# TensorE hand-over from the attention windows to the expert phase: the wait before the warm-up matmuls, and the warm-up matmuls themselves

A Trainium2 kernel in raw Bass, reviewed for correctness before it was run.

## The reference

~~~python
import numpy as np
import jax
import jax.numpy as jnp
def _softmax(x, axis=-1):
    return jax.nn.softmax(x, axis=axis)
def _gelu(x):
    return jax.nn.gelu(x, approximate=True)
def _silu(x):
    return jax.nn.silu(x)
def _sigmoid(x):
    return jax.nn.sigmoid(x)
def _layernorm(x, axis=-1, eps=1e-05):
    m = jnp.mean(x, axis=axis, keepdims=True)
    v = jnp.var(x, axis=axis, keepdims=True)
    return (x - m) / jnp.sqrt(v + eps)
def _scatter_add(tgt, idx, src, axis=0):
    return tgt.at[idx].add(src)
def _segment_sum(src, seg, n):
    return jax.ops.segment_sum(src, seg, n)
kernel_name = 'mk_vit_tower_postln_d1_tok_img256_r4_6442ec'
def setup_inputs(seed: int=0):
    np.random.seed(seed)
    _w = jnp.asarray
    def _rec_inputs():
        import jax
        import jax.numpy as jnp
        _rk = jax.random.key(seed)
        x = -0.000395706 + 0.999959 * jax.random.normal(jax.random.fold_in(_rk, 1), (32, 1, 224, 224), jnp.float32)
        return x
    x = _rec_inputs()
    def _L0_tok_setup():
        import jax, jax.numpy as jnp
        import numpy as np
        IMAGE_SIZE = 224
        PATCH_SIZE = 7
        EMBED_DIM = 64
        NUM_PATCHES = (IMAGE_SIZE // PATCH_SIZE) ** 2
        PATCH_DIM = PATCH_SIZE ** 2
        key = jax.random.key(seed)
        kx, kw, kb, kp = jax.random.split(key, 4)
        x = jax.random.normal(kx, (64, 1, IMAGE_SIZE, IMAGE_SIZE), dtype=jnp.float32)
        bound = 1.0 / np.sqrt(PATCH_DIM)
        W = jax.random.uniform(kw, (EMBED_DIM, PATCH_DIM), minval=-bound, maxval=bound, dtype=jnp.float32)
        b = jax.random.uniform(kb, (EMBED_DIM,), minval=-bound, maxval=bound, dtype=jnp.float32)
        pos = jax.random.uniform(kp, (1, NUM_PATCHES, EMBED_DIM), dtype=jnp.float32)
        return {'x': x, 'W': W, 'b': b, 'pos': pos}
    _L0_tok_all = _L0_tok_setup()
    _L0_tok_in = {k: v for k, v in _L0_tok_all.items() if k in ('W', 'b', 'pos')}
    del _L0_tok_all
    def _L0_attn_setup():
        import jax, jax.numpy as jnp
        import numpy as np
        import math
        B, S, D = (4, 1024, 64)
        key = jax.random.key(seed)
        ks = jax.random.split(key, 9)
        s = 1.0 / math.sqrt(D)
        return {'src': jax.random.normal(ks[0], (B, S, D), dtype=jnp.float32), 'Wq': jax.random.normal(ks[1], (D, D), dtype=jnp.float32) * s, 'bq': jax.random.normal(ks[2], (D,), dtype=jnp.float32) * s, 'Wk': jax.random.normal(ks[3], (D, D), dtype=jnp.float32) * s, 'bk': jax.random.normal(ks[4], (D,), dtype=jnp.float32) * s, 'Wv': jax.random.normal(ks[5], (D, D), dtype=jnp.float32) * s, 'bv': jax.random.normal(ks[6], (D,), dtype=jnp.float32) * s, 'Wo': jax.random.normal(ks[7], (D, D), dtype=jnp.float32) * s, 'bo': jax.random.normal(ks[8], (D,), dtype=jnp.float32) * s}
    _L0_attn_all = _L0_attn_setup()
    _L0_attn_in = {k: v for k, v in _L0_attn_all.items() if k in ('Wq', 'bq', 'Wk', 'bk', 'Wv', 'bv', 'Wo', 'bo')}
    del _L0_attn_all
    def _L0_ffn_setup():
        import math
        import jax, jax.numpy as jnp
        import numpy as np
        CAPACITY_FACTOR = 1.25
        key = jax.random.key(seed)
        ks = jax.random.split(key, 5)
        B, L, D, F, E = (8, 2048, 64, 256, 8)
        h = jax.random.normal(ks[0], (B, L, D), dtype=jnp.float32)
        gate_w = jax.random.normal(ks[1], (D, E), dtype=jnp.float32) * 0.02
        gate_b = jnp.zeros((E,), dtype=jnp.float32)
        w1 = jax.random.normal(ks[2], (E, D, F), dtype=jnp.float32) * (1.0 / math.sqrt(D))
        b1 = jnp.zeros((E, F), dtype=jnp.float32)
        w2 = jax.random.normal(ks[3], (E, F, D), dtype=jnp.float32) * (1.0 / math.sqrt(F))
        b2 = jnp.zeros((E, D), dtype=jnp.float32)
        return {'h': h, 'gate_w': gate_w, 'gate_b': gate_b, 'w1': w1, 'b1': b1, 'w2': w2, 'b2': b2}
    _L0_ffn_all = _L0_ffn_setup()
    _L0_ffn_in = {k: v for k, v in _L0_ffn_all.items() if k in ('gate_w', 'gate_b', 'w1', 'b1', 'w2', 'b2')}
    del _L0_ffn_all
    return {'x': x, 'L0_tok_W': _L0_tok_in['W'], 'L0_tok_b': _L0_tok_in['b'], 'L0_tok_pos': _L0_tok_in['pos'], 'L0_attn_Wq': _L0_attn_in['Wq'], 'L0_attn_bq': _L0_attn_in['bq'], 'L0_attn_Wk': _L0_attn_in['Wk'], 'L0_attn_bk': _L0_attn_in['bk'], 'L0_attn_Wv': _L0_attn_in['Wv'], 'L0_attn_bv': _L0_attn_in['bv'], 'L0_attn_Wo': _L0_attn_in['Wo'], 'L0_attn_bo': _L0_attn_in['bo'], 'L0_ffn_gate_w': _L0_ffn_in['gate_w'], 'L0_ffn_gate_b': _L0_ffn_in['gate_b'], 'L0_ffn_w1': _L0_ffn_in['w1'], 'L0_ffn_b1': _L0_ffn_in['b1'], 'L0_ffn_w2': _L0_ffn_in['w2'], 'L0_ffn_b2': _L0_ffn_in['b2']}
def reference(x, L0_tok_W, L0_tok_b, L0_tok_pos, L0_attn_Wq, L0_attn_bq, L0_attn_Wk, L0_attn_bk, L0_attn_Wv, L0_attn_bv, L0_attn_Wo, L0_attn_bo, L0_ffn_gate_w, L0_ffn_gate_b, L0_ffn_w1, L0_ffn_b1, L0_ffn_w2, L0_ffn_b2):
    import jax
    import jax.numpy as jnp
    def _L0_tok_ref(x, W, b, pos):
        import jax, jax.numpy as jnp
        import numpy as np
        IMAGE_SIZE = 224
        PATCH_SIZE = 7
        EMBED_DIM = 64
        NUM_PATCHES = (IMAGE_SIZE // PATCH_SIZE) ** 2
        PATCH_DIM = PATCH_SIZE ** 2
        B = x.shape[0]
        p = PATCH_SIZE
        n = IMAGE_SIZE // p
        patches = x.reshape(B, n, p, n, p).transpose(0, 1, 3, 2, 4).reshape(B, n * n, p * p)
        out = jnp.einsum('bnd,ed->bne', patches, W) + b + pos
        return out
    def _L0_attn_ref(src, Wq, bq, Wk, bk, Wv, bv, Wo, bo):
        import jax, jax.numpy as jnp
        import numpy as np
        import math
        B, S, D = (4, 1024, 64)
        q = src @ Wq.T + bq
        k = src @ Wk.T + bk
        v = src @ Wv.T + bv
        row_mask = (q[:, :, 0] != 0) & (k[:, :, 0] != 0)
        mask = row_mask[:, :, None]
        scale = 1.0 / math.sqrt(D)
        scores = jnp.einsum('bid,bjd->bij', q, k) * scale
        scores = jnp.where(mask, scores, jnp.float32(-1000000000.0))
        prob = jax.nn.softmax(scores, axis=-1)
        prob = jnp.where(mask, prob, 0.0)
        out = jnp.einsum('bij,bjd->bid', prob, v)
        return out @ Wo.T + bo
    def _L0_ffn_ref(h, gate_w, gate_b, w1, b1, w2, b2):
        import math
        import jax, jax.numpy as jnp
        import numpy as np
        CAPACITY_FACTOR = 1.25
        B, L, D = h.shape
        E = gate_w.shape[1]
        T = B * L
        C = max(1, math.ceil(CAPACITY_FACTOR * T / E))
        x = h.reshape(T, D)
        logits = x @ gate_w + gate_b
        probs = jax.nn.softmax(logits, axis=-1)
        idx = jnp.argmax(probs, axis=-1)
        prb = jnp.take_along_axis(probs, idx[:, None], axis=1)[:, 0]
        one_hot = jax.nn.one_hot(idx, E, dtype=jnp.float32)
        pos = (jnp.cumsum(one_hot, axis=0) * one_hot).sum(-1).astype(jnp.int32) - 1
        kept = pos < C
        pos_safe = jnp.where(kept, pos, C)
        buf = jnp.zeros((E, C, D), dtype=h.dtype).at[idx, pos_safe].set(x, mode='drop')
        hmid = jax.nn.relu(jnp.einsum('ecd,edf->ecf', buf, w1) + b1[:, None, :])
        ybuf = jnp.einsum('ecf,efd->ecd', hmid, w2) + b2[:, None, :]
        pos_g = jnp.minimum(pos, C - 1)
        y_tok = ybuf[idx, pos_g] * (prb * kept)[:, None]
        y = y_tok.reshape(B, L, D)
        y = jnp.nan_to_num(y, nan=0.0, posinf=10000.0, neginf=-10000.0)
        return y
    h = _L0_tok_ref(x, L0_tok_W, L0_tok_b, L0_tok_pos)
    h = _layernorm(h + _L0_attn_ref(h, L0_attn_Wq, L0_attn_bq, L0_attn_Wk, L0_attn_bk, L0_attn_Wv, L0_attn_bv, L0_attn_Wo, L0_attn_bo), axis=-1)
    h = _layernorm(h + _L0_ffn_ref(h, L0_ffn_gate_w, L0_ffn_gate_b, L0_ffn_w1, L0_ffn_b1, L0_ffn_w2, L0_ffn_b2), axis=-1)
    return h
_drawn_inputs = setup_inputs
def setup_inputs(seed=0):
    import zlib
    import numpy as np
    out = dict(_drawn_inputs(seed))
    spreads = {'L0_ffn_gate_b': (0.0, 0.1), 'L0_ffn_b1': (0.0, 0.8), 'L0_ffn_b2': (0.0, 0.8)}
    factors = {'L0_attn_bq': 4.446, 'L0_attn_bk': 8.0}
    for name, (base, spread) in spreads.items():
        noise = np.random.default_rng([zlib.crc32(name.encode()), seed]).standard_normal(out[name].shape)
        drawn = base * np.exp(spread * noise) if base else spread * noise
        out[name] = jnp.asarray(drawn.astype(out[name].dtype))
    for name, factor in factors.items():
        out[name] = (out[name] * factor).astype(out[name].dtype)
    return out
~~~

## The kernel before

This version passed the check below.

Parts that the change does not touch are left out, as marked.

~~~python
from contextlib import ExitStack
import numpy as np
import concourse.bass as bass
from concourse import mybir
F32 = mybir.dt.float32
F32R = mybir.dt.float32r
BF16 = mybir.dt.bfloat16
U32 = mybir.dt.uint32
ALU = mybir.AluOpType
ACT = mybir.ActivationFunctionType
AX = mybir.AxisListType
NB = 32
S = 1024
D = 64
PATCH = 49
P = 128
NT = S // P
T = NB * S
E = 8
FF = 256
CAP = -(-5 * T // (4 * E))
SLOTS = E * CAP
EPS = 1e-5
FAR = float(1 << 20)
FMAX = 3.4028235e38
ROW = D + 2
KTOK = D + 1 + PATCH
KA = D + 1
CG = D + E
GH = CG + 2
GP = D - 1 + GH
GT = CG + 1
HALF = 512
CH = 1024
NCH = CAP // CH
NIN = 5
HB = FF // P
AI = 20
NINIT = SLOTS // P // AI
def build(nc, x, posT, tok_bc, tok_w, wqk, woT, wv, gw, bo_col, bv_col, gb_row,
          w1, w2, b2, ident, centre, strict, sumcol, desc, slot0, tok0, out):
    slots = nc.dram_tensor("slots", (SLOTS, ROW), F32, kind="Internal").ap()
    with ExitStack() as ctx:
        def sb(name, shape, dt=F32):
            return ctx.enter_context(nc.sbuf_tensor(name, shape, dt))
        def ps(name, shape):
            return ctx.enter_context(nc.psum_tensor(name, shape, F32))
        def sem(name):
            return ctx.enter_context(nc.semaphore(name))
        c_id = sb("c_id", [P, P])
        c_centre = sb("c_centre", [D, D])
        c_strict = sb("c_strict", [P, P])
# ... lines 53 to 84 left out
        mx = sb("mx", [P, 2, NT])
        pT = [sb(f"pT{i}", [P, S]) for i in range(4)]
        vv = sb("vv", [P, 2, NT, D])
        hh = sb("hh", [P, 2, NT, GH])
# ... lines 89 to 140 left out
        b_ix = sb("b_ix", [P, NIN, NT], U32)
        p_misc = ps("p_misc", [P, 2, HALF])
        p_sm = ps("p_sm", [P, 2, HALF])
        p_st = ps("p_st", [P, 2, HALF])
        p_u = ps("p_u", [P, 2, HALF])
        def flat(t):
            return t[:, :, :].rearrange("p a b -> p (a b)")
# ... lines 148 to 165 left out
        o0_stored = [sem(f"o0_stored{i}") for i in range(2)]
        scattered = [sem(f"scattered{i}") for i in range(2)]
        const_set = sem("const_set")
        pool_set = sem("pool_set")
# ... lines 170 to 216 left out
        POOL_SET = 2
        GS = 13
        NW = 20
        def of_parity(n, p, per):
            return (per // 2) * n + per - (per // 2) * p
        def run_windows(eng, step):
            def has(b):
                return lambda k: 0 <= b + k < NB
            for b in range(-2, 3):
                step(b, b % 2, has(b))
            with eng.Fori(0, (NB - 8) // 2) as i:
                step(2 * i + 3, 1, has(3))
                step(2 * i + 4, 0, has(3))
            for b in range(NB - 5, NB + 2):
                step(b, b % 2, has(b))
        def after(eng, s, value):
# ... lines 233 to 240 left out
        def run_pairs(eng, step):
            step(0, True, False)
            with eng.Fori(1, E // 2 - 1) as i:
                step(i, False, False)
            step(E // 2 - 1, False, True)
        def chunk_in(i, m):
            return 16 * (2 * NCH // NIN) * i + 16 * (m // NIN) + 16
        block = ctx.enter_context(nc.Block())
        @block.sync
        def _(sp):
            for dst, src in ((w_oT[:, :], woT), (w_v[:, :], wv), (w_bv[:, :], bv_col), (c_id[:, :], ident),
                             (w_bl[:, 0:D], ident[0:D, 0:D]), (w_bl[:, D:KA], bo_col),
                             (xt[0:D, 0, :], posT), (xt[0:D, 1, :], posT)):
# ... lines 254 to 259 left out
                    .then_inc(o0_stored[p], 16)
            def step(b, par, has):
                if has(3) and has(1):
                    sp.wait_ge(v_done, 2 * b + 4)
                    sp.dma_start(xt[KA:KTOK, 1 - par, :], x[b + 3, :, :]).then_inc(x_loaded[1 - par], 16)
                if has(2):
                    sp.wait_ge(hi_ready, b + 3)
                    sp.wait_ge(lo_ready, b + 3)
                    if has(0):
                        sp.wait_ge(st_done, NT * b + NT)
                    for dst, src in ((mQ[par][0:D, :], hi[par][0:D, :]), (mQ[par][D:P, :], hi[par][0:D, :]),
                                     (sK[par][0:D, :], hi[par][D:P, :]), (sK[par][D:P, :], lo[par][D:P, :]),
                                     (mR[par][0:D, :], lo[par][0:D, :]), (sR[par][0:D, :], hi[par][D:P, :])):
                        sp.dma_start(dst.bitcast(F32), src.bitcast(F32)).then_inc(spread[par], 16)
                if has(-1) and has(0):
                    store_default(b - 1, 1 - par)
            run_windows(sp, step)
            def load_expert(e, q):
                sp.dma_start(b_w1[:, q, :], w1[e, :, :]).then_inc(e_loaded[q], 16)
                sp.dma_start(b_w2[:, q, :, :], w2[e, :, :, :]).then_inc(e_loaded[q], 16)
                sp.dma_start(b_b2[:, q, :], b2[e, :, :]).then_inc(e_loaded[q], 16)
            def load_chunk(c, r):
                sp.dma_start(b_in[:, r, :, :], slots_c[c, :, :, :]).then_inc(c_loaded[r], 16)
            load_expert(0, 0)
            load_expert(1, 1)
            for p in range(2):
                sp.wait_ge(scattered[p], 16 * NT * NB // 2)
            for c in range(NIN):
                load_chunk(c, c)
            store_default(NB - 1, (NB - 1) % 2)
            def pair(i, first, last):
                for m in range(2 * NCH):
                    if not (last and m + NIN >= 2 * NCH):
                        sp.wait_ge(b_o_ready, 2 * NCH * i + m + 1)
                        load_chunk(2 * NCH * i + m + NIN, m % NIN)
                    if not last and m % NCH == NCH - 1:
                        load_expert(2 * i + 2 + m // NCH, m // NCH)
            run_pairs(sp, pair)
            for p in range(2):
                sp.wait_ge(o0_stored[p], 16 * NB // 2)
            for r in range(NIN):
                sp.wait_ge(b_scattered[r], 16 * NT * E * NCH // NIN)
        @block.tensor
        def _(pe):
            pe.wait_ge(w_loaded, 16 * NW)
            pe.wait_ge(setup_v, 1)
            pe.matmul(p_misc[0:D, 0, 0:D], w_v[:, :], w_oTp[:, :], start=True, stop=True)
            pe.matmul(p_misc[0:D, 1, 0:E], c_centre[:, :], w_g[:, :], start=True, stop=True)
            pe.matmul(p_sm[0:D, 0, 0:1], w_oTp[:, :], w_bv[:, :], start=True, stop=True)\
                .then_inc(setup_p, 1)
            pe.wait_ge(setup_v, 2)
            pe.matmul(p_st[0:KA, 0, 0:CG], w_bl[:, :], w_cg[:, :], start=True, stop=True)
            pe.matmul(p_st[:, 1, 0:CG], w_lj[:, :], w_cg[:, :], start=True, stop=True)\
                .then_inc(setup_p, 1)
            pe.wait_ge(const_set, 1)
            pe.matmul(p_u[0:KTOK, 0, 0:2 * D], w_e[:, :], w_qk[:, :], start=True, stop=True)
            pe.wait_ge(setup_v, 3)
            pe.matmul(p_u[0:KTOK, 1, 0:GP], w_e[:, :], w_all[:, :], start=True, stop=True)\
                .then_inc(setup_p, 1)
            pe.wait_ge(setup_v, 4)
            def qk_product(n, p):
                pe.wait_ge(x_loaded[p], of_parity(n, p, 16))
                if isinstance(n, int) and n == 1:
                    pe.wait_ge(lo_ready, 1)
                after(pe, v_ready, 2 * n - 2)
                for a in range(2):
                    last = pe.matmul(p_misc[:, a, :], w_qkx[:, :],
                                     xt[0:KTOK, p, a * HALF:(a + 1) * HALF], start=True, stop=True)
                last.then_inc(qk_done, 1)
            def project(n, p, r, qk_next):
                if r == 0:
                    if qk_next:
                        pe.wait_ge(lo_ready, n + 2)
                    after(pe, t_ready, n - 1)
                else:
                    pe.wait_ge(v_ready, 2 * n + 1)
                for j in range(4):
                    t = 4 * r + j
                    last = pe.matmul(p_misc[:, j // 2, (j % 2) * GP:(j % 2 + 1) * GP],
                                     xt[0:KTOK, p, t * P:(t + 1) * P], w_px[:, :], start=True, stop=True)
                last.then_inc(v_done, 1)
            def max_scores(n, p, j):
                if j == 0:
                    pe.wait_ge(spread[p], of_parity(n, p, 96))
                    after(pe, shift_ready, n)
                    after(pe, pos_read, n - 2)
                after(pe, max_done, NT * n + j)
                for a in range(2):
                    last = pe.matmul(p_sm[:, a, :], mQ[p][:, j * P:(j + 1) * P],
                                     sK[p][:, a * HALF:(a + 1) * HALF], start=True, stop=True)
                last.then_inc(sm_done, 1)
            def max_turn(n, p):
                wait_apart(pe, max_done, NT * n + NT)
                pe.transpose(p_sm[0:NT, 0, 0:P], mx[:, p, :], c_id[:, :]).then_inc(mt_done, 1)
            def scores(n, p, k):
                if k == 0:
                    pe.wait_ge(shift_ready, n + 1)
                after(pe, exp_done, NT * n + k)
                for a in range(2):
                    pe.matmul(p_st[:, a, :], sK[p][:, k * P:(k + 1) * P],
                              mQ[p][:, a * HALF:(a + 1) * HALF], start=True, stop=False)
                for a in range(2):
                    last = pe.matmul(p_st[:, a, :], sR[p][0:D + NT, k * P:(k + 1) * P],
                                     mR[p][0:D + NT, a * HALF:(a + 1) * HALF], start=False, stop=True)
                last.then_inc(st_done, 1)
            def weighted_sum(n, p, r, halves=(0, 1)):
                if r == 0:
                    pe.wait_ge(v_ready, 2 * n + 2)
                    after(pe, u_ready, n)
                pe.wait_ge(exp_done, NT * n + 2 * r + 2)
                for a in halves:
                    for k in (2 * r, 2 * r + 1):
                        c = D * (k % 2)
                        last = pe.matmul(p_u[c:c + D, a, :], vv[:, p, k, :],
                                         pT[k % 4][:, a * HALF:(a + 1) * HALF],
                                         start=(r == 0), stop=(r == 3))
                if 1 in halves:
                    last.then_inc(pv_done, 1)
            def turn_sums(n, qk_next):
                pe.wait_ge(u_ready, n + 1)
                if qk_next:
                    pe.wait_ge(lo_ready, n + 4)
                else:
                    after(pe, v_ready, 2 * min(n + 2, NB))
                for j in range(NT):
                    last = pe.matmul(p_misc[:, j // 4, (j % 4) * GT:(j % 4 + 1) * GT],
                                     uu[:, j * P:(j + 1) * P], w_j[:, :], start=True, stop=True)
                last.then_inc(turn_done, 1)
            def positions(n):
                pe.wait_ge(oh_ready, n + 1)
                after(pe, tail_g, GS * n)
                pe.wait_ge(max_done, NT * min(n + 3, NB) if isinstance(n, int) else NT * n + 3 * NT)
                pe.matmul(p_pos, ones16[:, :], per_column(acc[:, :], E), start=True, stop=False)
                for j in range(NT):
                    pe.matmul(p_pos[:, j:NT, :], id16[:, :],
                              oh[:, j, :].unsqueeze(1).broadcast_to([P, NT - j, E]),
                              start=False, stop=False, skip_group_check=j > 0)
                pe.matmul(p_pos, strict16[:, :], per_column(ohs[:, :], E), start=False, stop=True)\
                    .then_inc(pos_done, 1)
            def step(b, par, has):
                q = 1 - par
                if has(0):
                    max_turn(b, par)
                if has(-2):
                    positions(b - 2)
                if has(2):
                    qk_product(b + 2, par)
                for k in range(NT):
                    if has(0):
                        scores(b, par, k)
                    if has(-1):
                        if k == 0:
                            weighted_sum(b - 1, q, 3)
                        if k == 1:
                            turn_sums(b - 1, has(2))
                    if k == 2 and has(0):
                        weighted_sum(b, par, 0, (0,))
                    if has(1):
                        max_scores(b + 1, q, k)
                        if k in (3, 6):
                            project(b + 1, q, k // 6, has(2))
                    if has(0):
                        if k == 2:
                            weighted_sum(b, par, 0, (1,))
                        if k in (4, 5):
                            weighted_sum(b, par, 1, (k - 4,))
                        if k == 7:
                            weighted_sum(b, par, 2)
            run_windows(pe, step)
            def rows_turn(i, m):
                c, r = 2 * NCH * i + m, m % NIN
                wait_apart(pe, c_loaded[r], chunk_in(i, m))
                wait_apart(pe, b_xT_ready, c)
                for j in range(NT):
                    last = pe.transpose(p_st[0:D, j // 4, (j % 4) * P:(j % 4 + 1) * P],
                                        b_in[:, r, j, 0:D], c_id[:, :])
                last.then_inc(b_t_done, 1)
            def hidden(c, q):
                pe.wait_ge(b_xT_ready, c + 1)
                for f in range(HB):
                    after(pe, b_relu, HB * c - HB + f + 1)
                    for a in range(2):
                        last = pe.matmul((p_sm, p_u)[f][:, a, :], b_w1[:, q, f * P:(f + 1) * P],
                                         b_xT[0:KA, a * HALF:(a + 1) * HALF], start=True, stop=True)
                    last.then_inc(b_h_done, 1)
            def pair(i, first, last):
                for m in range(2 * NCH):
                    c, q = 2 * NCH * i + m, m // NCH
                    if m % NCH == 0:
                        pe.wait_ge(e_loaded[q], 48 * (i + 1))
                    hidden(c, q)
                    if not (last and m == 2 * NCH - 1):
                        rows_turn(i, m + 1)
                    pe.wait_ge(b_relu, HB * c + HB)
                    after(pe, b_y_read, c - 1)
                    for j in range(NT):
                        for f in range(HB):
                            mm = pe.matmul(p_y[m % 2][:, j, :], b_h[:, f, j * P:(j + 1) * P],
                                           b_w2[:, q, f, :], start=(f == 0), stop=(f == HB - 1))
                    mm.then_inc(b_y_done, 1)
            for p in range(2):
                pe.wait_ge(scattered[p], 16 * NT * NB // 2)
            for a in range(2):
                pe.matmul(p_u[:, a, :], c_id[:, :], pT[a][:, 0:HALF], start=True, stop=True)
            rows_turn(0, 0)
            run_pairs(pe, pair)
        @block.scalar
        def _(act):
            for dst, src in ((w_g[:, :], gw), (c_centre[:, :], centre), (w_e[0:D, 0:D], ident[0:D, 0:D]),
                             (w_e[0:D, D:KA], tok_bc), (w_e[0:D, KA:KTOK], tok_w), (w_qk[:, :], wqk),
                             (c_sum[:, :], sumcol), (c_strict[:, :], strict), (c_desc[:, :], desc),
                             (c_slot0[:, :], slot0), (c_tok[:, :], tok0), (c_gb[:, :], gb_row)):
                act.dma_start(dst, src).then_inc(w_loaded, 16)
            act.wait_ge(setup_v, 4)
            def qk_high(n, p):
                act.wait_ge(qk_done, n + 1)
                if not isinstance(n, int) or n >= 2:
                    act.wait_ge(spread[p], of_parity(n - 2, p, 96))
                act.activation(hi[p][:, :], flat(p_misc), ACT.Copy).then_inc(hi_ready, 1)
            def v_copy(n, p, r):
                act.wait_ge(v_done, 2 * n + r + 1)
                if r == 0:
                    after(act, pv_done, 4 * n - 4)
                    after(act, uc_ready, n - 1)
                pv = p_misc[:, :, 0:2 * GP].rearrange("p a (t c) -> p a t c", c=GP)
                t = slice(4 * r, 4 * r + 4)
                act.activation(vv[:, p, t, 0:D - 1].rearrange("p (a t) c -> p a t c", a=2),
                               pv[:, :, :, 0:D - 1], ACT.Copy)
                act.activation(hh[:, p, t, :].rearrange("p (a t) c -> p a t c", a=2),
                               pv[:, :, :, D - 1:GP], ACT.Copy).then_inc(v_ready, 1)
            def exponent(n, k):
                act.wait_ge(st_done, NT * n + k + 1)
                after(act, pv_done, 4 * n + k // 2 - 1)
                act.activation(pT[k % 4][:, :], flat(p_st), ACT.Exp).then_inc(exp_done, 1)
            def u_copy(n):
                act.wait_ge(pv_done, 4 * n + 4)
                after(act, turn_done, n)
                act.activation(uu[:, :], flat(p_u), ACT.Copy).then_inc(u_ready, 1)
            def square(n):
                act.wait_ge(uc_ready, n + 1)
                after(act, vs_ready, n)
                act.activation(sq[:, :, :], uc[:, :, 0:D], ACT.Square).then_inc(sq_ready, 1)
            def gate_exp(n):
                act.wait_ge(gap_ready, n + 1)
                after(act, prob_ready, n)
                act.activation(ex[:, :, :], ld[:, :, :], ACT.Exp).then_inc(ex_ready, 1)
            def step(b, par, has):
                q = 1 - par
                if has(2):
                    qk_high(b + 2, par)
                for k in range(NT):
                    if k == 1 and has(-1):
                        u_copy(b - 1)
                    if has(0):
                        exponent(b, k)
                    if k == 3 and has(-1):
                        square(b - 1)
                    if k == 7 and has(-1):
                        gate_exp(b - 1)
                    if k in (3, 6) and has(1):
                        v_copy(b + 1, q, k // 6)
            run_windows(act, step)
            def xT_copy(c):
                act.wait_ge(b_t_done, c + 1)
                after(act, b_h_done, HB * c)
                act.activation(b_xT[0:D, :], flat(p_st)[0:D, :], ACT.Copy).then_inc(b_xT_ready, 1)
            def squares(c):
                act.wait_ge(b_c_ready, c + 1)
                act.activation(b_sq[:, :, :], b_c[:, :, :], ACT.Square).then_inc(b_sq_ready, 1)
            def deviation(c):
                act.wait_ge(b_vs_ready, c + 1)
                act.activation(b_sd[:, :], b_vs[:, :], ACT.Sqrt, bias=b_eps[:, 0:1], scale=1.0 / D)\
                    .then_inc(b_sd_ready, 1)
            def pair(i, first, last):
                for m in range(2 * NCH):
                    c = 2 * NCH * i + m
                    after(act, b_y_done, c)
                    for f in range(HB):
                        act.wait_ge(b_h_done, HB * c + f + 1)
                        act.activation(b_h[:, f, :], flat((p_sm, p_u)[f]), ACT.Relu)\
                            .then_inc(b_relu, 1)
                    lag = 1 if first and m < 3 else 2
                    if first and m < 3:
                        xT_copy(c + 1)
                    if not (first and m in (0, 3)):
                        squares(c - lag)
                    if not (first and m < 3 or last and m == 2 * NCH - 1):
                        xT_copy(c + 1)
                    if not (first and m in (0, 3)):
                        deviation(c - lag)
            act.wait_ge(pool_set, POOL_SET)
            xT_copy(0)
            run_pairs(act, pair)
            for c in range(E * NCH - 2, E * NCH):
                squares(c)
                deviation(c)
        @block.vector
        def _(dve):
            links = [1]
            def link(ins):
                links[0] += 1
                ins.then_inc(set_link, 1)
                dve.wait_ge(set_link, links[0])
            dve.memset(xt[D:KA, :, :], 1.0)
            dve.memset(b_xT[D:KA, :], 1.0)
            dve.memset(vv[:, :, :, D - 1:D], 1.0)
            for p in range(2):
                dve.memset(sR[p][D:D + NT, :].bitcast(F32), 1.0)
            dve.memset(ones16[:, :], 1.0)
            dve.memset(c_half[:, :], -0.5)
            dve.memset(w_all[:, :], 0.0)
            dve.memset(w_e[D:KA, :], 0.0).then_inc(set_link, 1)
            dve.wait_ge(set_link, 1)
            dve.memset(w_e[D:KA, D:KA], 1.0)
            dve.memset(b_eps[:, :], EPS)
            dve.memset(b_big[:, 0, :], 1e4)
            dve.memset(b_big[:, 1, :], -1e4)
            dve.memset(b_big[:, 2, :], 0.0)
            dve.memset(acc[:, :], 0.0).then_inc(const_set, 1)
            dve.wait_ge(const_set, 1)
            dve.wait_ge(w_loaded, 16 * NW)
            dve.tensor_scalar(w_oTp[:, :], w_oT[:, :], w_oT[:, D - 1:D], None, ALU.subtract)\
                .then_inc(setup_v, 1)
            dve.tensor_copy(id16[:, :], c_id[:, :])
            dve.tensor_copy(strict16[:, :], c_strict[:, :])
            dve.tensor_scalar(c_neg[:, :], c_id[0:E, 0:E], -1.0, None, ALU.mult)
            dve.tensor_copy(w_all[:, GP - 2:GP - 1], w_qk[:, 0:1])
            dve.tensor_copy(w_all[:, GP - 1:GP], w_qk[:, D:D + 1])
            dve.tensor_copy(w_j[:, GT - 1:GT], c_sum[:, :])
            dve.tensor_copy(w_cg[:, 0:D], c_centre[:, :])
            dve.tensor_copy(w_lj[:, 0:D], c_id[0:D, 0:D])
            link(dve.tensor_copy(w_lj[:, D:P], c_id[0:D, 0:D]))
            dve.wait_ge(setup_p, 1)
            dve.tensor_copy(w_all[0:D, 0:D - 1], p_misc[0:D, 0, 0:D - 1])
            dve.tensor_copy(w_cg[:, D:CG], p_misc[0:D, 1, 0:E])
            dve.tensor_copy(w_lj[:, D - 1:D], p_sm[0:D, 0, 0:1])
            dve.tensor_copy(w_lj[:, P - 1:P], p_sm[0:D, 0, 0:1]).then_inc(setup_v, 1)
            dve.wait_ge(setup_p, 2)
            dve.tensor_copy(w_all[:, D - 1:D - 1 + CG], p_st[0:KA, 0, 0:CG])
            dve.tensor_copy(w_j[:, 0:CG], p_st[:, 1, 0:CG]).then_inc(setup_v, 1)
            dve.wait_ge(setup_p, 3)
            dve.tensor_scalar(w_qkx[:, 0:D], p_u[0:KTOK, 0, 0:D], D ** -0.5, None, ALU.mult)
            dve.tensor_copy(w_qkx[:, D:2 * D], p_u[0:KTOK, 0, D:2 * D])
            dve.tensor_copy(w_px[:, :], p_u[0:KTOK, 1, 0:GP]).then_inc(setup_v, 1)
            def qk_low(n, p):
                dve.wait_ge(hi_ready, n + 1)
                if not isinstance(n, int) or n >= 2:
                    dve.wait_ge(spread[p], of_parity(n - 2, p, 96))
                dve.tensor_tensor(lo[p][:, :], flat(p_misc), hi[p][:, :].bitcast(F32), ALU.subtract)\
                    .then_inc(lo_ready, 1)
            def row_max(n, p, j):
                dve.wait_ge(sm_done, NT * n + j + 1)
                if j == 0:
                    after(dve, mt_done, n - 1)
                dve.tensor_reduce(mx[:, p, j:j + 1], flat(p_sm), AX.X, ALU.max).then_inc(max_done, 1)
            def shift(n, p):
                dve.wait_ge(mt_done, n + 1)
                after(dve, st_done, NT * n - NT)
                dve.tensor_tensor(
                    mR[p][D:D + NT, :].rearrange("p (b c) -> p b c", c=P),
                    p_sm[0:NT, 0, 0:P].unsqueeze(1).broadcast_to([NT, NT, P]),
                    c_neg[:, :].unsqueeze(2).broadcast_to([NT, NT, P]), ALU.mult).then_inc(shift_ready, 1)
            TS = 3
            def attend(n, p):
                def step(i, ins):
                    ins.then_inc(tail_v, 1)
                    dve.wait_ge(tail_v, TS * n + i)
                dve.wait_ge(turn_done, n + 1)
                dve.wait_ge(v_ready, 2 * n + 2)
                after(dve, uc_ready, n)
                dve.reciprocal(rs[:, :].rearrange("p (a t) -> p a t", a=2), turned[:, :, :, GT - 1])
                step(1, dve.tensor_scalar(kz[:, :], hh[:, p, :, GH - 1], 0.0, None, ALU.not_equal))
                step(2, dve.scalar_tensor_tensor(out=mk[:, :], in0=hh[:, p, :, GH - 2], scalar=0.0,
                                                 in1=kz[:, :], op0=ALU.not_equal, op1=ALU.mult))
                step(3, dve.tensor_tensor(rm[:, :], rs[:, :], mk[:, :], ALU.mult))
                dve.tensor_tensor(four(tt[:, :, :]), turned[:, :, :, 0:CG],
                                  four(per_token(rm[:, :], CG)), ALU.mult).then_inc(t_ready, 1)
            def sum_squares(n):
                dve.wait_ge(sq_ready, n + 1)
                after(dve, rstd_ready, n)
                dve.tensor_reduce(vs[:, :], sq[:, :, :], AX.X, ALU.add).then_inc(vs_ready, 1)
            def gate_step(n, i, ins):
                ins.then_inc(tail_g, 1)
                dve.wait_ge(tail_g, GS * n + i)
            def gate_logits(n):
                dve.wait_ge(rstd_ready, n + 1)
                gate_step(n, 1, dve.tensor_tensor(lg[:, :, :], uc[:, :, D:CG],
                                                  per_token(rstd[:, :], E), ALU.mult))
                gate_step(n, 2, dve.tensor_tensor(lb[:, :, :], lg[:, :, :],
                                                  per_column(c_gb[:, :], E), ALU.add))
                gate_step(n, 3, dve.tensor_reduce(lm[:, :], lb[:, :, :], AX.X, ALU.max))
            def gate_gaps(n):
                after(dve, ex_ready, n)
                dve.tensor_tensor(ld[:, :, :], lb[:, :, :], per_token(lm[:, :], E), ALU.subtract)\
                    .then_inc(gap_ready, 1)
                dve.wait_ge(gap_ready, n + 1)
                gate_step(n, 4, dve.scalar_tensor_tensor(
                    out=pri[:, :, :], in0=ld[:, :, :], scalar=0.0, in1=per_column(c_desc[:, :], E),
                    op0=ALU.is_equal, op1=ALU.mult))
                gate_step(n, 5, dve.tensor_reduce(pm[:, :], pri[:, :, :], AX.X, ALU.max))
            def gate_choice(n):
                gate_step(n, 6, dve.tensor_tensor(oh[:, :, :], pri[:, :, :], per_token(pm[:, :], E),
                                                  ALU.is_equal))
                with nc.allow_low_precision("counts up to 8"):
                    dve.tensor_reduce(ohs[:, :], oh[:, :, :].rearrange("p j e -> p e j"), AX.X, ALU.add)\
                        .then_inc(oh_ready, 1)
            def probability(n, p):
                dve.wait_ge(ex_ready, n + 1)
                gate_step(n, 7, dve.tensor_reduce(se[:, :], ex[:, :, :], AX.X, ALU.add))
                after(dve, scattered[p], of_parity(n - 2, p, 16 * NT) if not isinstance(n, int) or n >= 2
                      else 0)
                dve.reciprocal(rows[:, p, :, D], se[:, :]).then_inc(prob_ready, 1)
# ... lines 672 to 708 left out
            BS = 10
            BP = 4
# ... lines 711 to 716 left out
            def chunk(i, m, start, end, base):
# ... lines 718 to 765 left out
                if not start:
# ... lines 767 to 769 left out
                    dve.tensor_tensor(b_o[:, r, :, :], b_c[:, :, :], per_token(b_rs[:, :], D), ALU.mult)\
                        .then_inc(b_o_ready, 1)
            chunk(0, -1, True, False, 0)
            def pair(i, first, last):
                for m in range(2 * NCH):
                    base = BP + BS * (2 * NCH * i + m)
                    if first and m < 2:
                        chunk(i, m, False, True, base)
                        chunk(i, m, True, False, base + BS - BP)
                    else:
                        chunk(i, m, False, last and m == 2 * NCH - 1, base)
            run_pairs(dve, pair)
        @block.gpsimd
        def _(pool):
# ... lines 784 to 799 left out
            PS = 7
# ... lines 801 to 810 left out
            def normalize(n, p):
# ... lines 812 to 815 left out
                if not isinstance(n, int) or n >= 2:
                    pool.wait_ge(scattered[p], of_parity(n - 2, p, 16 * NT))
                pool.tensor_tensor(rows[:, p, :, 0:D], uc[:, :, 0:D], per_token(rstd[:, :], D), ALU.mult)
                counted(n, 3, pool.tensor_copy(rows[:, p, :, D + 1], c_tok[:, :]))
# ... lines 820 to 828 left out
            def scatter(n, p, tiles):
# ... lines 830 to 833 left out
                for j in tiles:
                    pool.indirect_dma_start(slots, bass.IndirectOffsetOnAxis(ap=idx[:, p, j:j + 1], axis=0),
                                            rows[:, p, j, :], None, bounds_check=SLOTS - 1,
                                            oob_is_err=False).then_inc(scattered[p], 16)
            def step(b, par, has):
                if has(-2):
# ... lines 840 to 851 left out
            for p in range(2):
                pool.wait_ge(o0_stored[p], 16 * NB // 2)
            def pair(i, first, last):
                for m in range(2 * NCH):
# ... lines 856 to 861 left out
_INS = ["x", "posT", "tok_bc", "tok_w", "wqk", "woT", "wv", "gw", "bo_col", "bv_col", "gb_row",
        "w1", "w2", "b2", "ident", "centre", "strict", "sumcol", "desc", "slot0", "tok0"]
def kernel(x, L0_tok_W, L0_tok_b, L0_tok_pos, L0_attn_Wq, L0_attn_bq, L0_attn_Wk, L0_attn_bk, L0_attn_Wv,
# ... lines 865 to 870 left out
    def columns(a):
        return a.reshape(*a.shape[:-1], P, NT).swapaxes(-1, -2).reshape(a.shape)
    patches = np.asarray(x).reshape(NB, n, 7, n, 7).transpose(0, 2, 4, 1, 3).reshape(NB, PATCH, S)
    wq, wk = np.asarray(L0_attn_Wq), np.asarray(L0_attn_Wk)
    up = np.concatenate([np.asarray(L0_ffn_w1), np.asarray(L0_ffn_b1)[:, None, :]], axis=1)
# ... lines 876 to 904 left out
    for name in _INS:
        a = np.ascontiguousarray(arrays[name])
        given[f"in_{name}"] = a
        args.append(nc.dram_tensor(f"in_{name}", a.shape, mybir.dt.from_np(a.dtype), kind="ExternalInput").ap())
    out = nc.dram_tensor("out_0", (NB, S, D), F32, kind="ExternalOutput").ap()
# ... lines 910 to 913 left out
~~~

## The change

TensorE would otherwise sit idle between the last attention window and the first expert chunk, while the last rows are scattered to `slots` and chunk 0 is loaded. The change starts the warm-up shortly before the scatters finish, at a count five tiles below the odd-parity total, and issues eight dummy matmuls into `p_u` instead of two. One more dummy matmul follows the transposes of chunk 0, so the array stays busy while ScalarE copies them out. Real data remains guarded by `c_loaded`, so the earlier wait only sets the moment at which the warm-up begins.

~~~diff
--- before.py
+++ after.py
@@ -456,13 +456,15 @@
                         for f in range(HB):
                             mm = pe.matmul(p_y[m % 2][:, j, :], b_h[:, f, j * P:(j + 1) * P],
                                            b_w2[:, q, f, :], start=(f == 0), stop=(f == HB - 1))
                     mm.then_inc(b_y_done, 1)
-            for p in range(2):
-                pe.wait_ge(scattered[p], 16 * NT * NB // 2)
-            for a in range(2):
-                pe.matmul(p_u[:, a, :], c_id[:, :], pT[a][:, 0:HALF], start=True, stop=True)
+            def keep_warm(n):
+                for a in range(n):
+                    pe.matmul(p_u[:, a % 2, :], c_id[:, :], pT[0][:, 0:HALF], start=True, stop=True)
+            pe.wait_ge(scattered[(NB - 1) % 2], 16 * (NT * NB // 2 - 5))
+            keep_warm(8)
             rows_turn(0, 0)
+            keep_warm(1)
             run_pairs(pe, pair)
         @block.scalar
         def _(act):
             for dst, src in ((w_g[:, :], gw), (c_centre[:, :], centre), (w_e[0:D, 0:D], ident[0:D, 0:D]),
~~~

## The check

The check is the build for the chip, then a run in the instruction-level simulator with its race detector on. The run must end, and the outputs must be finite and agree with the reference within bounds. The ways it can end:

A. it passes
B. a data race: two accesses to the same memory (SBUF, PSUM or DRAM) that nothing orders, a PSUM bank conflict among them
C. a semaphore race: a wait that different increments can meet, or an increment or clear that is not ordered with a wait and can change what the wait sees
D. deadlock or hang: instructions wait on each other for ever, whether the build finds the cycle, the simulator stops, or the run times out
E. NaN or inf turns up in an output or on the way
F. wrong values: finite, but they differ from the reference by more than the check allows
G. a read of memory that was never written or still holds another tile's data, or an access out of bounds
H. the build refuses the kernel: no space, an operand or instruction that the hardware rules do not allow, or a check of the builder such as low-precision accumulation
I. the chip stops the program with an error

## The review, before the run

**Order of `slots` and `b_in`.** TensorE no longer waits for all scatters. It reads no DRAM itself. `rows_turn(0, 0)` waits for `c_loaded[0]` at `chunk_in(0, 0)` = 16. SP issues that load only after `sp.wait_ge(scattered[p], 16 * NT * NB // 2)` for both parities. The rows therefore still land before they are loaded and transposed. Safe.

**`p_u`.** Its last attention reader is `u_copy(31)`. `turn_sums(31)` has TensorE wait for `u_ready` at 32 before `keep_warm(8)`. The dummies are closed groups (`start=True, stop=True`) in banks 0 and 1. The later `hidden` writes of `p_u` come from the same engine in program order, also with `start=True`. ScalarE reads `p_u` only after `b_h_done`, which follows `keep_warm(1)`. The repeated overwrites have no semaphore between them, but TensorE writes PSUM in issue order, and the kernel already relies on that when it accumulates. Safe.

**`pT[0]`.** Its last write is `exponent(31, 4)`. `weighted_sum(31, ..., 3)` waits for `exp_done` at 256, and nothing writes `pT` afterwards. Shape and dtype match the old dummy: [128, 128] by [128, 512], fp32. Values are finite.

**`p_st`, `p_sm`, `p_misc`.** Dropping the direct full wait also drops an ordering edge to the tail's readers. It is restored through the scatters, SP's wait, the chunk load and `c_loaded[0]`. `hidden` additionally waits for `b_xT_ready`. Safe.

**Deadlock.** The odd parity totals 16 · 8 · 16 = 2048 and the new threshold is 16 · 123 = 1968, so it is reached. Scattering batch 31 needs `positions(31)`, which TensorE issues before this wait.

**The semaphore wait itself.** This is the place that deserves the least trust: `pe.wait_ge(scattered[(NB - 1) % 2], 16 * (NT * NB // 2 - 5))`.

- The odd batches before 31 contribute 15 · 128 = 1920. `normalize(31)` waits for `of_parity(29, 1, 128)` = 64 · 29 + 64 = 1920, so those are complete before batch 31 is issued.
- Batch 31 is eight indirect DMAs from `for j in tiles:`, each ending in `.then_inc(scattered[p], 16)`. The shown loop has no wait between them.
- The threshold is 1920 + 48, three DMAs' worth out of eight that may be in flight together.

Nothing says which three. The Trainium skill's DMA page says that each DMA's count arrives as up to 16 separate engine completions, that one queue does not complete in FIFO order, and that two DMAs in flight on one semaphore can jointly fill a wait. So 1968 can be met by tiles 0–2, by another three tiles, or by fragments of all eight. The increments of the remaining five are not ordered with the wait either. Splitting `tiles` over several `scatter` calls would not help unless an omitted line waits for the first group to complete.

The visible DMA waits elsewhere avoid this. `w_loaded` is awaited at its total, `spread` at whole batches of 96, and `c_loaded` has one semaphore per ring slot. `x_loaded`, `scattered` and `o0_stored` are split by parity although each serves one issuing queue. The old wait here used the full total, which only one set of increments can reach.

No value depends on the early release, so wrong numbers or NaN are unlikely. A detector that checks semaphores apart from data should still reject an ambiguous wait. The version passes if the detector treats DMAs of one queue as completing in order, or ignores waits that guard no data.

Chances: A 25%, B 4%, C 66%, D 1%, E 0.5%, F 1%, G 0.5%, H 1.5%, I 0.5%.

Forecast: C

## The result

The version failed with a semaphore race.

~~~text
SemaphoreRace: PE (I-1894) waits for semaphore $109 scattered1 >= 1968, which can be met by Pool (I-6889) (incremented it to 1808), Pool (I-6892) (incremented it to 1824), Pool (I-6895) (incremented it to 1840), Pool (I-6898) (incremented it to 1856), Pool (I-6901) (incremented it to 1872), Pool (I-6904) (incremented it to 1888), Pool (I-6912) (incremented it to 1904), Pool (I-6915) (incremented it to 1920), Pool (I-6983) (incremented it to 1936), Pool (I-6986) (incremented it to 1952), Pool (I-6989) (incremented it to 1968) and also by Pool (I-6889) (incremented it to 1808), Pool (I-6892) (incremented it to 1824), Pool (I-6895) (incremented it to 1840), Pool (I-6898) (incremented it to 1856), Pool (I-6901) (incremented it to 1872), Pool (I-6904) (incremented it to 1888), Pool (I-6912) (incremented it to 1904), Pool (I-6915) (incremented it to 1920), Pool (I-6998) (incremented it to 2016), Pool (I-7001) (incremented it to 2032), Pool (I-7004) (incremented it to 2048): on hardware the wait may pass after either.
~~~

## The repair

A later version passed the same check. Against the failing version:

~~~diff
--- before.py
+++ after.py
@@ -454,20 +454,20 @@
                     after(pe, b_y_read, c - 1)
                     for j in range(NT):
                         for f in range(HB):
                             mm = pe.matmul(p_y[m % 2][:, j, :], b_h[:, f, j * P:(j + 1) * P],
                                            b_w2[:, q, f, :], start=(f == 0), stop=(f == HB - 1))
                     mm.then_inc(b_y_done, 1)
             def keep_warm(n):
                 for a in range(n):
                     pe.matmul(p_u[:, a % 2, :], c_id[:, :], pT[0][:, 0:HALF], start=True, stop=True)
-            pe.wait_ge(scattered[(NB - 1) % 2], 16 * (NT * NB // 2 - 5))
-            keep_warm(8)
+            pe.wait_ge(tail_g, GS * NB)
+            keep_warm(14)
             rows_turn(0, 0)
             keep_warm(1)
             run_pairs(pe, pair)
         @block.scalar
         def _(act):
             for dst, src in ((w_g[:, :], gw), (c_centre[:, :], centre), (w_e[0:D, 0:D], ident[0:D, 0:D]),
                              (w_e[0:D, D:KA], tok_bc), (w_e[0:D, KA:KTOK], tok_w), (w_qk[:, :], wqk),
                              (c_sum[:, :], sumcol), (c_strict[:, :], strict), (c_desc[:, :], desc),
                              (c_slot0[:, :], slot0), (c_tok[:, :], tok0), (c_gb[:, :], gb_row)):
~~~

## Why

The fault is the new line `pe.wait_ge(scattered[(NB - 1) % 2], 16 * (NT * NB // 2 - 5))`. With `NB` = 32 and `NT` = 8 it waits on `scattered[1]` for 16 · 123 = 1968, which matches `scattered1 >= 1968` in the message.

The count goes as follows. Sixteen odd batches each issue eight indirect DMAs that end in `.then_inc(scattered[p], 16)`, 128 per batch and 2048 in all. Batch 29 is the fifteenth of them and takes the count from 1792 to 1920. Those are the eight increments 1808 to 1920 that appear in both of the tool's sets.

`normalize` waits for `of_parity(n - 2, p, 16 * NT)`, which for n = 31 is 1920. Batch 29 is therefore complete before batch 31 is issued, and batch 31 goes from 1920 to 2048. The threshold lies 48 above 1920, three DMAs into a group of eight.

The two sets differ only there. One takes I-6983, I-6986 and I-6989, which brought the count to 1936, 1952 and 1968 in the simulated run. The other takes I-6998, I-7001 and I-7004, which in that run came last, at 2016, 2032 and 2048. Either three would lift 1920 to 1968, and the tool finds no order between them. The shown part of the loop in `scatter` holds no wait between two DMAs. Hence the words "on hardware the wait may pass after either".

The wait that was removed asked for `16 * NT * NB // 2`, which is the total. A wait for the total can be met only by all the increments, so it passed.

In the repair one line removes the fault: `pe.wait_ge(tail_g, GS * NB)`. TensorE no longer waits on `scattered` at all. `tail_g` is counted by VectorE in `gate_step`, which increments by 1 and then runs `dve.wait_ge(tail_g, GS * n + i)` before the next step. Those increments form a chain. At `GS` = 13 per batch, 13 · 32 = 416 is the end of the last batch's count. The shown code has steps 1 to 7; the rest are in lines left out.

This is a cure and not a silencing, since the ambiguous wait is gone. The data needs no substitute: `rows_turn(0, 0)` still waits for `c_loaded[0]`, and SP loads chunk 0 only after both full `scattered` totals.

`keep_warm(14)` in place of `keep_warm(8)` has no part in the cure. It only adds dummy matmuls, and it fits a wait that may release at a different time. The definition of `keep_warm`, the call `keep_warm(1)` and the use of `pT[0]` are in the failing version and in the passing one alike.

The evidence does not settle two things. A wait at the batch boundary 1920 might also pass; not run. The time between `tail_g` at 416 and the arrival of chunk 0 is not shown, so neither is the benefit of fourteen matmuls.

## On a chip

The ambiguity exists on a chip too: the Trainium skill's DMA page says that each DMA's count arrives in parts from engines that finish independently, and that a later DMA's early engine completions can fill a wait meant for an earlier DMA when both are in flight on one semaphore. In this kernel it would move only the start of the dummy matmuls, because by the code they read `c_id` and `pT[0]`, overwrite `p_u`, and guard no scattered row; wrong output is not expected, though no chip run is shown.

## The review in hindsight

The review forecast C and named the line. The deciding step was the arithmetic "The threshold is 1920 + 48, three DMAs' worth out of eight that may be in flight together", followed by "Nothing says which three". Each of the tool's two sets takes exactly three increments of batch 31, and the two threes differ.

Two supporting steps also held. It used the wait for 1920 in `normalize` to show that batch 29 was not the ambiguous part, and batch 29 indeed stands in both sets. It then kept the semaphore question apart from the data question, closing the latter through `c_loaded[0]` and SP's full waits. The repair relies on that same path.

The 25% on A rested on the possibility that the detector treats DMAs of one queue as finishing in order, or ignores waits that guard no data. The run refutes both. No flaw in the tracing shows.

## What to carry to other kernels

When a wait on a DMA semaphore is moved to an earlier count, work out which DMAs can be in flight at that count. A threshold inside a group of unordered DMAs can be met by different members of it; the group's full total needs all of them, provided that no other increment of that semaphore can arrive before the wait passes.
The race detector rejected this wait even though it guards only dummy work and the real data is ordered elsewhere. For an early start signal, prefer a count whose increments are already chained, as the shown steps of `tail_g` are here, and check separately what orders the real data.
